# A change to a kernel

A Trainium2 kernel in Tile for eight cores. Each change is traced through the code before it is run; then its result is given, and at the end why.

## The inputs

From the reference program:

~~~python
kernel_name = 'mk_seq_postln_d1_jaxref_r8_1ee1c7'
~~~

The reference program's inputs, by name, type and shape, before any split over the cores:

~~~text
L0_attn_x: bfloat16 [16, 256, 128]
L0_attn_Wq: bfloat16 [128, 128]
L0_attn_Wk: bfloat16 [128, 128]
L0_attn_Wv: bfloat16 [128, 128]
L0_attn_Wo: bfloat16 [128, 128]
L0_attn_bo: bfloat16 [128]
L0_ffn_ln1_g: bfloat16 [128]
L0_ffn_ln1_b: bfloat16 [128]
L0_ffn_ln2_g: bfloat16 [128]
L0_ffn_ln2_b: bfloat16 [128]
L0_ffn_wq: bfloat16 [128, 128]
L0_ffn_bq: bfloat16 [128]
L0_ffn_wk: bfloat16 [128, 128]
L0_ffn_bk: bfloat16 [128]
L0_ffn_wv: bfloat16 [128, 128]
L0_ffn_bv: bfloat16 [128]
L0_ffn_wo: bfloat16 [128, 128]
L0_ffn_bo: bfloat16 [128]
L0_ffn_gate_w: bfloat16 [128, 8]
L0_ffn_gate_b: bfloat16 [8]
L0_ffn_w1: bfloat16 [8, 128, 512]
L0_ffn_b1: bfloat16 [8, 512]
L0_ffn_w2: bfloat16 [8, 512, 128]
L0_ffn_b2: bfloat16 [8, 128]
~~~

## The kernel

This version passes the check below.

~~~python
import contextlib
import numpy as np
from concourse import mybir
BF = mybir.dt.bfloat16
FH = mybir.dt.float16
F32 = mybir.dt.float32
ACTF = mybir.ActivationFunctionType
ALU = mybir.AluOpType
AX = mybir.AxisListType
P = 128
EPS = 1e-5
SCALE = 8.0 ** -0.5
SHIFT = -32.0
BIG = 1e30
def input_shard_spec():
    return {"L0_attn_x": (("core_a", "core_b", "hbm"), None, None)}
def kernel(tc, ins, outs):
    nc = tc.nc
    a = lambda n: ins["L0_attn_" + n]
    f = lambda n: ins["L0_ffn_" + n]
    out = outs[0]
    with contextlib.ExitStack() as st:
        const = st.enter_context(tc.sbuf_pool(name="const", bufs=1))
        work = st.enter_context(tc.sbuf_pool(name="work", bufs=2))
        ppool = st.enter_context(tc.sbuf_pool(name="ppool", bufs=12))
        midp = st.enter_context(tc.sbuf_pool(name="midp", bufs=4))
        psS = st.enter_context(tc.psum_pool(name="psS", bufs=3))
        psO = st.enter_context(tc.psum_pool(name="psO", bufs=2))
        psG = st.enter_context(tc.psum_pool(name="psG", bufs=3))
        ctab = np.zeros((P, 12), np.float32)
        for p in range(P):
            ctab[p, (p // 8) % 4] = 1.0
        ctab[:, 4:12] = 8.0 - np.arange(8)
        ctab_d = nc.inline_tensor(ctab)
        identb = const.tile([P, P], BF, name="identb")
        identh = const.tile([P, P], FH, name="identh")
        for t in (identb, identh):
            nc.gpsimd.memset(t[:], 0.0)
            nc.gpsimd.affine_select(
                out=t[:], in_=t[:], compare_op=ALU.not_equal, fill=1.0, base=0, pattern=[[-1, P]], channel_multiplier=1
            )
        MASK_PE = (0,1,2,3)
        maskneg = const.tile([P, P], BF, name="maskneg")
        nc.gpsimd.memset(maskneg[:], 0.0)
        nc.gpsimd.affine_select(
            out=maskneg[:],
            in_=maskneg[:],
            compare_op=ALU.is_ge,
            fill=-BIG,
            base=0,
            pattern=[[1, P]],
            channel_multiplier=-1,
        )
        wz = const.tile([P, 512], BF, name="wz")
        nc.vector.memset(wz[:].bitcast(F32), 0.0)
        KTq = []
        for b in range(2):
            t = const.tile([P, 4, 256], FH, name=f"KTq{b}")
            nc.vector.memset(t[:].rearrange("p j k -> p (j k)").bitcast(F32), 0.0)
            KTq.append(t)
        x_sb = const.tile([P, 4, P], BF, name="x_sb")
        xv = a("x").rearrange("b (c p) d -> p b c d", p=P)
        nc.sync.dma_start(out=x_sb[:, 0:2, :], in_=xv[:, 0])
        W = {}
        ct = const.tile([P, 12], F32, name="ct")
        for nm, eng in (("Wq", nc.sync), ("Wk", nc.scalar), (None, nc.sync), ("Wv", nc.scalar)):
            if nm is None:
                eng.dma_start(out=ct[:], in_=ctab_d[:, :])
                continue
            W[nm] = const.tile([P, P], BF, name="W_" + nm)
            eng.dma_start(out=W[nm][:], in_=a(nm)[:, :])
        hm, ew = ct[:, 0:4], ct[:, 4:12]
        nc.sync.dma_start(out=x_sb[:, 2:4, :], in_=xv[:, 1])
        W["Wo"] = const.tile([P, P], BF, name="W_Wo")
        nc.sync.dma_start(out=W["Wo"][:], in_=a("Wo")[:, :])
        def row_bc(src, n, name, eng):
            t = const.tile([P, n], BF, name=name)
            eng.dma_start(out=t[:], in_=src.rearrange("(o n) -> o n", o=1).broadcast_to([P, n]))
            return t
        bo_bc = row_bc(a("bo"), P, "bo_bc", nc.sync)
        col = {}
        def ld_col(nm):
            col[nm] = const.tile([P, 1], BF, name="c_" + nm)
            nc.sync.dma_start(out=col[nm][:], in_=f(nm).rearrange("(p o) -> p o", o=1))
        ld_col("ln1_g")
        ld_col("ln1_b")
        for nm in ("wk", "wq", "wv", "wo"):
            W[nm] = const.tile([P, P], BF, name="W_" + nm)
            nc.sync.dma_start(out=W[nm][:], in_=f(nm)[:, :])
            if nm == "wk":
                ld_col("bk")
            if nm == "wq":
                ld_col("bq")
        bv_bc = row_bc(f("bv"), P, "bv_bc", nc.sync)
        bof_bc = row_bc(f("bo"), P, "bof_bc", nc.sync)
        ld_col("ln2_g")
        ld_col("ln2_b")
        gb_bc = row_bc(f("gate_b"), 8, "gb_bc", nc.sync)
        gw = const.tile([P, 8], BF, name="gw")
        nc.sync.dma_start(out=gw[:], in_=f("gate_w")[:, :])
        w1 = const.tile([P, 8, 512], BF, name="w1")
        w2 = const.tile([P, 8, 4, P], BF, name="w2")
        b2 = const.tile([8, P], BF, name="b2")
        V = {}
        for L in range(2):
            for b in range(2):
                V[L, b] = const.tile([P, 2, 16, 9], FH, name=f"V{L}{b}")
                nc.gpsimd.memset(V[L, b][:, :, :, 8:9], 1.0)
        ones = const.tile([P, P], BF, name="ones")
        nc.gpsimd.memset(ones[:], 1.0 / P)
        mhalf = const.tile([P, 4], F32, name="mhalf")
        nc.gpsimd.memset(mhalf[:], -0.5)
        nc.sync.dma_start(out=b2[:], in_=f("b2")[:, :])
        b1r = const.tile([32, P], BF, name="b1r")
        nc.sync.dma_start(out=b1r[:], in_=f("b1").rearrange("e (c f) -> (e c) f", f=P))
        for q in range(4):
            nc.sync.dma_start(out=w1[:, 2 * q : 2 * q + 2], in_=f("w1")[2 * q : 2 * q + 2].rearrange("e h f -> h e f"))
            nc.sync.dma_start(
                out=w2[:, 2 * q : 2 * q + 2], in_=f("w2")[2 * q : 2 * q + 2].rearrange("e (c f) h -> f e c h", f=P)
            )
        ohp = []
        for u in range(4):
            t = const.tile([P, P], BF, name=f"ohp{u}")
            nc.gpsimd.memset(t[:], 0.0)
            ohp.append(t)
        def mm(o, l, r, start=True, stop=True):
            nc.tensor.matmul(o, l, r, start=start, stop=stop, skip_group_check=True)
        def transposed(src, ident, dt, n):
            ps = psG.tile([P, n, P], dt, name="tp", tag="G")
            for t in range(n):
                nc.tensor.transpose(ps[:, t, :], src[:, t, :], ident[:])
            return ps[:].rearrange("p t q -> p (t q)")
        quad = [slice(32 * j, 32 * j + 32) for j in range(4)]
        QK = {}
        def qkv0(b, hT):
            QT = work.tile([P, 256], FH, name="QT", tag="QT")
            QTm = work.tile([P, 4, 256], FH, name="QTm", tag="QTm")
            pq = psG.tile([P, 256], F32, name="q", tag="G")
            mm(pq[:], W["Wq"][:], hT[:])
            pk = psG.tile([P, 256], F32, name="k", tag="G")
            mm(pk[:], W["Wk"][:], hT[:])
            nc.vector.tensor_copy(QT[:], pq[:])
            if b == 0:
                for j in range(4):
                    nc.scalar.activation(KTq[b][quad[j], j], pk[quad[j]], ACTF.Copy)
                for i in range(4):
                    nc.vector.tensor_scalar(QTm[:, i], QT[:], hm[:, i : i + 1], None, ALU.mult)
            else:
                KT = work.tile([P, 256], FH, name="KT", tag="KT")
                nc.vector.tensor_copy(KT[:], pk[:])
                nc.vector.tensor_copy(KTq[b][quad[0], 0], KT[quad[0]])
                for i in range(4):
                    nc.vector.tensor_scalar(QTm[:, i], QT[:], hm[:, i : i + 1], None, ALU.mult)
                for j in range(1, 4):
                    nc.vector.tensor_copy(KTq[b][quad[j], j], KT[quad[j]])
            QK[0, b] = (QTm, KTq[b])
            yield
            pv = psG.tile([P, 2, P], F32, name="vps", tag="G")
            for t in range(2):
                mm(pv[:, t], hT[:, t * P : (t + 1) * P], W["Wv"][:])
            nc.vector.tensor_copy(V[0, b][:, :, :, 0:8], pv[:].rearrange("p t (h d) -> p t h d", d=8))
            yield
        def qkv1(b, t, hT):
            if t == 0:
                QK[1, b] = (work.tile([P, 4, 256], FH, name="QTm1", tag="QTm1"), KTq[b])
            QTm = QK[1, b][0]
            ts = slice(t * P, (t + 1) * P)
            pqk = psG.tile([P, 2, P], F32, name="qk", tag="G")
            mm(pqk[:, 1], W["wk"][:], hT[:, ts])
            mm(pqk[:, 0], W["wq"][:], hT[:, ts])
            KT = work.tile([P, P], FH, name="KT1", tag="KT1")
            nc.vector.tensor_scalar(KT[:], pqk[:, 1], col["bk"][:], None, ALU.add)
            QT = work.tile([P, P], FH, name="QT1", tag="QT1")
            nc.vector.tensor_scalar(QT[:], pqk[:, 0], col["bq"][:], None, ALU.add)
            nc.vector.tensor_copy(KTq[b][quad[0], 0, ts], KT[quad[0]])
            for j in range(1, 4):
                nc.gpsimd.tensor_copy(KTq[b][quad[j], j, ts], KT[quad[j]])
            for i in range(4):
                nc.vector.tensor_scalar(QTm[:, i, ts], QT[:], hm[:, i : i + 1], None, ALU.mult)
            yield
            pv = psG.tile([P, P], F32, name="vps", tag="G")
            mm(pv[:], ones[:], bv_bc[:], stop=False)
            mm(pv[:], hT[:, ts], W["wv"][:], start=False)
            o_ap = V[1, b][:, t, :, 0:8]
            src = pv[:].rearrange("p (h d) -> p h d", d=8)
            if b == 0:
                nc.scalar.activation(o_ap, src, ACTF.Copy)
            else:
                nc.vector.tensor_copy(o_ap, src)
            yield
        recs = const.tile([P, 8, 16], F32, name="recs")
        nrec = [0]
        def normalize(O, nq):
            n0 = nrec[0]
            nrec[0] = (n0 + nq) % 8
            rec = recs[:, n0 : n0 + nq]
            nc.vector.reciprocal(rec, O[:, :, :, 8])
            ctx = work.tile([P, nq, P], FH, name="ctx", tag="ctx")
            for t in range(nq):
                nc.vector.tensor_tensor(
                    ctx[:, t].rearrange("p (h d) -> p h d", d=8),
                    O[:, t, :, 0:8],
                    rec[:, t].unsqueeze(2).broadcast_to([P, 16, 8]),
                    ALU.mult,
                )
            return ctx
        def proj_out(ret, ctx, n, wo, res, bias):
            ps = psG.tile([P, n, P], F32, name="po", tag="G")
            for t in range(n):
                mm(ps[:, t], *res(t), start=(t == 0), stop=False)
                mm(ps[:, t], ones[:], bias[:], start=False, stop=False)
            ctxT = work.tile([P, n * P], FH, name="ctxT", tag="ctxT")
            nc.vector.tensor_copy(ctxT[:], transposed(ctx, identh, FH, n))
            yield
            for t in range(n):
                mm(ps[:, t], ctxT[:, t * P : (t + 1) * P], wo[:], start=False)
            ret.append(ps)
            yield
        def ln_stats(y, n):
            mv = work.tile([P, n, 2], F32, name="mv", tag="mv")
            for t in range(n):
                bn = work.tile([P, 6], F32, name="bn", tag="bn")
                nc.vector.bn_stats(bn[:], y[:, t])
                nc.vector.bn_aggr(mv[:, t], bn[:])
            return mv
        def exps(S, **kw):
            Pt = ppool.tile([P, 4, P], BF, name="Pt", tag="Pt")
            nc.scalar.activation(Pt[:].rearrange("p c q -> p (c q)"), S[:], ACTF.Exp, scale=SCALE, **kw)
            return Pt
        def causal(v, pat):
            nc.gpsimd.affine_select(
                out=v, in_=v, compare_op=ALU.is_ge, fill=0.0, base=0, pattern=pat + [[1, P]], channel_multiplier=-1
            )
        OO, PP = {}, {}
        def S_step(s, part=None):
            L, v = divmod(s, 8) if s < 8 else (1, s - 8)
            u, j = divmod(v, 4)
            b = u if L == 0 else u // 2
            qt = u % 2
            QTm, Kq = QK[L, b]
            tiles = PP.setdefault(s, {})
            if L == 0:
                src = [(kt, q) for kt, q in ((0, 0), (0, 1), (1, 1))]
            else:
                src = [(kt, qt) for kt in range(2)]
            for n, (kt, q) in enumerate(src):
                if part is not None and n != part:
                    continue
                S = psS.tile([P, 512], F32, name="S", tag="S")
                on_pe = L == 0 and kt == q and s in MASK_PE
                if on_pe:
                    mm(S[:], identb[:], maskneg[:].unsqueeze(1).broadcast_to([P, 4, P]), stop=False)
                mm(S[:], Kq[:, j, kt * P : (kt + 1) * P], QTm[:, :, q * P : (q + 1) * P], start=not on_pe)
                if L == 0:
                    Pt = exps(S)
                    if kt == q and not on_pe:
                        causal(Pt[:], [[0, 4]])
                else:
                    Pt = exps(S, bias=SHIFT)
                tiles[n] = Pt
        def warm(rhs=None):
            rhs = wz[:] if rhs is None else rhs
            t = psS.tile([P, 512], F32, name="warm", tag="S")
            n = rhs.shape[-1]
            mm(t[:, 0:n], rhs[:, 0:P], rhs)
        def PV_step(s, part=None):
            L, v = divmod(s, 8) if s < 8 else (1, s - 8)
            u, j = divmod(v, 4)
            b = u if L == 0 else u // 2
            Vt = V[L, b]
            T = PP[s]
            for t in range(2) if L == 0 else range(1):
                if part is not None and t != part:
                    continue
                key = (0, u, t) if L == 0 else (1, u)
                if j == 0:
                    OO[key] = psO.tile([P, 1, 16, 9], F32, name="O", tag="O")
                O = OO[key]
                for i in range(4):
                    h = 4 * j + i
                    if L == 0 and t == 0:
                        mm(O[:, 0, h], T[0][:, i], Vt[:, 0, h])
                    else:
                        lo, hi = (1, 2) if L == 0 else (0, 1)
                        mm(O[:, 0, h], T[lo][:, i], Vt[:, 0, h], stop=False)
                        mm(O[:, 0, h], T[hi][:, i], Vt[:, 1, h], start=False)
        live = {}
        x1s, lows = [None] * 2, {}
        def stage_a(b):
            xT = work.tile([P, 256], BF, name="xT", tag="xT")
            live["x"] = xT[:]
            nc.vector.tensor_copy(xT[:], transposed(x_sb[:, 2 * b : 2 * b + 2], identb, BF, 2))
            yield
            yield from qkv0(b, xT)
        def stage_c(b, t):
            ctx = normalize(OO[0, b, t], 1)
            ret = []
            yield from proj_out(ret, ctx, 1, W["Wo"], lambda _: (identb[:], x_sb[:, 2 * b + t]), bo_bc)
            ps = ret[0]
            if t == 0:
                lows[b] = (
                    work.tile([P, 2, 2], F32, name="mvc", tag="mvc"),
                    work.tile([P, 2], F32, name="q", tag="q"),
                    work.tile([P, 2], F32, name="r", tag="r"),
                    work.tile([P, 2, P], FH, name="xh", tag="xh"),
                    work.tile([P, 256], FH, name="hT", tag="hT"),
                )
            mv, q, r, xh, hT = lows[b]
            bn = work.tile([P, 6], F32, name="bn", tag="bn")
            nc.vector.bn_stats(bn[:], ps[:, 0])
            nc.vector.bn_aggr(mv[:, t], bn[:])
            nc.vector.tensor_scalar(q[:, t : t + 1], mv[:, t, 1:2], 1.0 + EPS, EPS * EPS, ALU.mult, ALU.add)
            nc.gpsimd.tensor_tensor(r[:, t : t + 1], q[:, t : t + 1], mhalf[:, 0:1], ALU.pow)
            nc.vector.tensor_scalar(xh[:, t], ps[:, 0], mv[:, t, 0:1], r[:, t : t + 1], ALU.subtract, ALU.mult)
            ts = slice(t * P, (t + 1) * P)
            nc.vector.tensor_scalar(
                hT[:, ts],
                transposed(xh[:, t : t + 1], identh, FH, 1),
                col["ln1_g"][:],
                col["ln1_b"][:],
                ALU.mult,
                ALU.add,
            )
            live["xh"], live["hT"] = xh[:, t], hT[:, ts]
            yield
            yield from qkv1(b, t, hT)
        def stage_c2(b):
            mv, q, r, xh, _ = lows[b]
            r0 = work.tile([P, 2], F32, name="r0", tag="r0")
            nc.vector.tensor_scalar(r0[:], mv[:, :, 1], EPS, None, ALU.add)
            nc.gpsimd.tensor_tensor(r0[:], r0[:], mhalf[:, 0:2], ALU.pow)
            nc.gpsimd.tensor_tensor(r[:], r[:], q[:], ALU.mult)
            nc.gpsimd.tensor_tensor(r0[:], r0[:], r[:], ALU.mult)
            x1 = const.tile([P, 2, P], FH, name=f"x1_{b}")
            for t in range(2):
                (nc.vector if b == 0 else nc.gpsimd).tensor_scalar(x1[:, t], xh[:, t], r0[:, t : t + 1], None, ALU.mult)
            x1s[b] = x1
        def rstd(mv):
            r = work.tile([P, 1], F32, name="r2", tag="r2")
            nc.vector.tensor_scalar(r[:], mv[:, 0, 1:2], EPS, None, ALU.add)
            nc.gpsimd.tensor_tensor(r[:], r[:], mhalf[:, 0:1], ALU.pow)
            return r
        G = {}
        def stage_e(u):
            b, qt = u // 2, u % 2
            ctx = normalize(OO[1, u], 1)
            ret = []
            yield from proj_out(ret, ctx, 1, W["wo"], lambda t: (identh[:], x1s[b][:, qt]), bof_bc)
            ps = ret[0]
            mv = ln_stats(ps, 1)
            r = rstd(mv)
            xh = work.tile([P, 1, P], FH, name="xh2", tag="xh2")
            nc.vector.tensor_scalar(xh[:, 0], ps[:, 0], mv[:, 0, 0:1], r[:], ALU.subtract, ALU.mult)
            x12 = const.tile([P, P], FH, name=f"x12{u}")
            nc.vector.tensor_tensor(x12[:], ps[:, 0], x1s[b][:, qt], ALU.add)
            hT = const.tile([P, P], FH, name=f"h2T{u}")
            nc.vector.tensor_scalar(
                hT[:], transposed(xh, identh, FH, 1), col["ln2_g"][:], col["ln2_b"][:], ALU.mult, ALU.add
            )
            ohT = const.tile([P, P], BF, name=f"ohT{u}")
            G[u] = (hT, ohp[u], ohT, x12)
            yield
            lg = psG.tile([P, 8], F32, name="lgp", tag="G")
            mm(lg[:], ones[:], gb_bc[:], stop=False)
            mm(lg[:], hT[:], gw[:], start=False)
            mx = work.tile([P, 1], F32, name="mx", tag="mx")
            nc.vector.tensor_reduce(out=mx[:], in_=lg[:], axis=AX.X, op=ALU.max)
            cand = work.tile([P, 8], F32, name="cand", tag="cand")
            nc.vector.scalar_tensor_tensor(cand[:], lg[:], mx[:], ew, ALU.is_ge, ALU.mult)
            mx2 = work.tile([P, 1], F32, name="mx2", tag="mx2")
            nc.vector.tensor_reduce(out=mx2[:], in_=cand[:], axis=AX.X, op=ALU.max)
            nc.vector.tensor_scalar(ohp[u][:, 0:8], cand[:], mx2[:], None, ALU.is_equal)
            yield
            nc.vector.tensor_copy(ohT[:], transposed(ohp[u][:].unsqueeze(1), identb, BF, 1))
            yield
        ON_DVE = {0: (0, 2, 4, 6), 1: (0, 3, 6), 2: (0, 3, 6), 3: (0, 3, 6)}
        b1T = const.tile([P, 8, 4], F32, name="b1T")
        nb1 = const.tile([P, 8, 4], BF, name="nb1")
        b1b = const.tile([P, 8, 4], BF, name="b1b")
        cst = {}
        cstT = {}
        for k in (0, 1):
            cst[k] = const.tile([P, P], FH, name=f"cst{k}")
            nc.gpsimd.memset(cst[k][:], 0.0)
            cstT[k] = const.tile([P, 8], FH, name=f"cstT{k}")
            nc.gpsimd.memset(cstT[k][:], 0.0)
        def b1_consts():
            ps = psG.tile([P, 32], BF, name="b1ps", tag="G")
            nc.tensor.transpose(ps[:], b1r[:], identb[0:32, 0:32])
            nc.vector.tensor_copy(b1T[:].rearrange("p e c -> p (e c)"), ps[:])
            nc.gpsimd.tensor_copy(b1b[:], b1T[:])
            nc.gpsimd.tensor_scalar(nb1[:], b1T[:], -1.0, None, ALU.mult)
        def moe_consts():
            pc = psG.tile([P, 8], F32, name="pc", tag="G")
            for e in range(8):
                for fc in range(4):
                    mm(pc[:, e : e + 1], w2[:, e, fc], b1b[:, e, fc : fc + 1], start=(e + fc == 0), stop=(fc == 3))
            nc.vector.tensor_copy(cstT[0][:, 0:7:2], pc[:, 0:7:2])
            nc.vector.tensor_copy(cstT[1][:, 0:7:3], pc[:, 0:7:3])
            yield
            for k in (0, 1):
                pt = psG.tile([8, P], FH, name="pt", tag="G")
                nc.tensor.transpose(pt[:], cstT[k][:], identh[:])
                nc.vector.tensor_tensor(cst[k][0:8], pt[:], b2[:], ALU.add)
            yield
        yms = {}
        mids, Ys = {}, {}
        def Z_step(k):
            u, e = divmod(k, 8)
            hT = G[u][0]
            z = psS.tile([P, 512], F32, name="z", tag="S")[:].rearrange("p (c t) -> p c t", c=4)
            for fc in range(4):
                mm(z[:, fc], w1[:, e, fc * P : (fc + 1) * P], hT[:], start=(fc == 0))
            mid = midp.tile([P, 4, P], BF, name="mid", tag="mid")
            if e in ON_DVE[u]:
                nc.vector.tensor_tensor(mid[:], z, nb1[:, e].unsqueeze(2).broadcast_to([P, 4, P]), ALU.max)
            else:
                for fc in range(4):
                    nc.scalar.activation(mid[:, fc], z[:, fc], ACTF.Relu, bias=b1T[:, e, fc : fc + 1])
            mids[k] = mid
        def D_step(k):
            u, e = divmod(k, 8)
            if e == 0:
                yms[u] = work.tile([P, 8, P], FH, name="ym", tag="ym")
            if e % 4 == 0:
                Ys[u] = psO.tile([P, 4, P], F32, name="Y", tag="O")
            Y, mid = Ys[u], mids.pop(k)
            for fc in range(4):
                mm(Y[:, e % 4], mid[:, fc], w2[:, e, fc], start=(e % 4 == 0 and fc == 0), stop=(fc == 3))
            if e % 4 == 3:
                g = e // 4
                oh = G[u][1]
                nc.vector.tensor_tensor(
                    yms[u][:, 4 * g : 4 * g + 4], Y[:], oh[:, 4 * g : 4 * g + 4].unsqueeze(2).broadcast_to([P, 4, P]), ALU.mult
                )
        def moe_out(u, hT, oh, ohT, x12, o):
            ym = yms[u]
            fin = psG.tile([P, P], F32, name="fin", tag="G")
            mm(fin[:], identh[:], x12[:], stop=False)
            mm(fin[:], ohT[:], cst[0 if u == 0 else 1][:], start=False, stop=False)
            for e in range(8):
                mm(fin[:], identh[:], ym[:, e], start=False, stop=(e == 7))
            mv = ln_stats(fin[:].unsqueeze(1), 1)
            r = rstd(mv)
            nc.vector.tensor_scalar(o, fin[:], mv[:, 0, 0:1], r[:], ALU.subtract, ALU.mult)
        o_tiles = []
        for u in range(4):
            o_tiles.append(const.tile([P, 1, P + 2 if u == 1 else P], BF, name=f"o_{u}"))
        okc = o_tiles[1][:, 0, P : P + 1]
        nc.gpsimd.memset(o_tiles[1][:, 0, P:], 1.0)
        def safe_check():
            clip = work.tile([P, P], F32, name="clip", tag="clip")
            rv = recs[:].rearrange("p t h -> p (t h)")
            nc.gpsimd.tensor_scalar(clip[:], rv, 1.0 / BIG, BIG, ALU.max, ALU.min)
            ok = work.tile([P, P], BF, name="ok", tag="ok")
            nc.vector.tensor_tensor(ok[:], clip[:], rv, ALU.is_equal)
            nc.vector.tensor_reduce(out=okc, in_=ok[:], axis=AX.X, op=ALU.min)
        gens = {"a0": stage_a(0), "a1": stage_a(1), **{f"c{b}{t}": stage_c(b, t) for b in range(2) for t in range(2)}}
        for u in range(4):
            gens[f"e{u}"] = stage_e(u)
        gens["mc"] = moe_consts()
        def run(prog):
            for tok in prog.split():
                if tok in gens:
                    next(gens[tok])
                elif tok[0] == "S":
                    n = tok[1:].rstrip("abc")
                    for part in tok[1 + len(n) :] or [None]:
                        S_step(int(n), part and "abc".index(part))
                elif tok[0] == "W":
                    n, _, k = tok[1:].partition(".")
                    for _ in range(int(n)):
                        warm(live[k] if k else None)
                elif tok[0] == "P":
                    n = tok[1:].rstrip("ab")
                    PV_step(int(n), "ab".index(tok[-1]) if len(n) < len(tok) - 1 else None)
                elif tok[0] == "Z":
                    Z_step(int(tok[1:]))
                elif tok[0] == "D":
                    D_step(int(tok[1:]))
                elif tok[0] == "f":
                    u = int(tok[1:])
                    moe_out(u, *G[u], o_tiles[u][:, 0, 0:P])
                elif tok == "x0" or tok == "x1":
                    stage_c2(int(tok[1]))
                elif tok == "ck":
                    safe_check()
                elif tok == "b1c":
                    b1_consts()
                elif tok == "c32":
                    for nm in ("bk", "bq"):
                        t = const.tile([P, 1], F32, name="c32_" + nm)
                        nc.gpsimd.tensor_copy(t[:], col[nm][:])
                        col[nm + "32"] = t
                else:
                    raise ValueError(tok)
        with tc.manual_schedule(engines={mybir.EngineType.PE}):
            run("W4 a0 a0 W2.x S0a S1a a0 a1 S2a P0a S3a P1a a1")
        run("c32 S0b S0c P2a S1b S1c P3a S2b P0b c00 S2c a1 S3b P1b S3c c00 P2b S4a S4b P3b c00 c01 S4c S5a c00 S5b c01 S5c c00 P4a S6a P4b c01")
        run("S6b P5a S6c P5b c01 S7a P6a S7b P6b c01 S7c S8a S9a P7a S10a P7b S11a")
        run("c10 S8b c10 S9b c11 P8 S10b c10 P9 S11b c11 c10 P10 c10 c11 P11 S12 c11 c11 b1c x0")
        run("S13 P12 S14 e0 e0 P13 x1 S15 P14 S16 P15 e0 e0 S17 P16 e1 e1 e0")
        run("S18 P17 Z0 S19 Z1 D0 P18 e1 e1 S20 Z2 D1 P19 e2 e2 e1 S21 Z3 D2 P20 mc mc S22 Z4 D3 P21")
        run("S23 Z5 D4 P22 e2 e2 P23 Z6 D5 e3 e3 e2 Z7 D6 Z8 D7 Z9 D8 Z10 D9 e3 e3 Z11 D10 Z12 D11 e3 Z13 D12")
        run("Z14 D13 Z15 D14 Z16 D15 f0 Z17 ck D16 Z18 D17 f1")
        run("Z19 D18 Z20 D19 Z21 D20 Z22 D21 Z23 D22 Z24 D23 Z25 D24 Z26 D25 f2")
        run("Z27 D26 Z28 D27 Z29 D28 Z30 D29 Z31 D30 D31 f3")
        def exact_attention(L, b):
            QTm, Kq = QK[L, b]
            Vt = V[L, b]
            Os = []
            for qt in range(2):
                O = psO.tile([P, 1, 16, 9], F32, name="Ox", tag="O")
                Os.append(O)
                for h in range(16):
                    j, i = divmod(h, 4)
                    S = psS.tile([P, 512], F32, name="S", tag="S")
                    mm(S[:, 0:256], QTm[:, i, qt * P : (qt + 1) * P], Kq[:, j, :])
                    sb = work.tile([P, 256], F32, name="sb", tag="sb")
                    nc.vector.tensor_copy(sb[:], S[:, 0:256])
                    if L == 0:
                        nc.gpsimd.affine_select(
                            out=sb[:],
                            in_=sb[:],
                            compare_op=ALU.is_ge,
                            fill=-BIG,
                            base=qt * P,
                            pattern=[[-1, 256]],
                            channel_multiplier=1,
                        )
                    m = work.tile([P, 1], F32, name="rm", tag="rm")
                    nc.vector.tensor_reduce(out=m[:], in_=sb[:], axis=AX.X, op=ALU.max)
                    nb = work.tile([P, 1], F32, name="nb", tag="nb")
                    nc.vector.tensor_scalar(nb[:], m[:], -SCALE, None, ALU.mult)
                    pe = work.tile([P, 2, P], BF, name="pe", tag="pe")
                    nc.scalar.activation(
                        pe[:].rearrange("p c k -> p (c k)"), sb[:], ACTF.Exp, scale=SCALE, bias=nb[:]
                    )
                    pT = work.tile([P, 256], BF, name="pT", tag="pT")
                    nc.vector.tensor_copy(pT[:], transposed(pe, identb, BF, 2))
                    o = O[:, 0, h]
                    mm(o, pT[:, 0:P], Vt[:, 0, h], stop=False)
                    mm(o, pT[:, P : 2 * P], Vt[:, 1, h], start=False)
            return Os
        ov = out.rearrange("(r b) (c p) d -> b c p r d", b=2, p=P)
        def gather(tiles, nm):
            ev = [const.tile([P, 8, t.shape[-1]], BF, name=f"{nm}{u}") for u, t in enumerate(tiles)]
            with tc.collective(replica_groups=[list(range(8))], shared_outs=[e[:] for e in ev], sems=4) as cc:
                for u in range(4):
                    cc.remote_dma_broadcast_einops(
                        ev[u][:], tiles[u][:, 0], remote_sem=cc.sems[u], repeat="R p f -> S p R f"
                    )
                for u in range(4):
                    cc.wait_inc(cc.sems[u], 16, acquire=[ev[u][:]])
            for u in range(4):
                nc.sync.dma_start(out=ov[u // 2, u % 2], in_=ev[u][:, :, 0:P])
            return ev
        ev = gather(o_tiles, "ev")
        pf = psG.tile([1, 8], F32, name="pf", tag="G")
        mm(pf[:], ones[:, 0:1], ev[1][:, :, P])
        mn = work.tile([1, 1], F32, name="mn", tag="mn")
        nc.vector.tensor_reduce(out=mn[:], in_=pf[:], axis=AX.X, op=ALU.min)
        flag = work.tile([1, 1], mybir.dt.int32, name="flag", tag="flag")
        nc.vector.tensor_scalar(flag[:], mn[:], 1.0, None, ALU.not_equal)
        unsafe = nc.values_load(flag[:], min_val=0, max_val=1)
        with tc.If(unsafe > 0, preferred_fallthrough_block=False):
            xo = [const.tile([P, 1, P], BF, name=f"xo_{u}") for u in range(4)]
            for b in range(2):
                for _ in stage_a(b):
                    pass
                Os = exact_attention(0, b)
                for t in range(2):
                    OO[0, b, t] = Os[t]
                    for _ in stage_c(b, t):
                        pass
                stage_c2(b)
                Os = exact_attention(1, b)
                for qt in range(2):
                    OO[1, 2 * b + qt] = Os[qt]
                    for _ in stage_e(2 * b + qt):
                        pass
            for u in range(4):
                for k in range(8 * u, 8 * u + 8):
                    Z_step(k)
                    D_step(k)
                moe_out(u, *G[u], xo[u][:, 0])
            gather(xo, "xev")
~~~

## The check

Each version is built for the chip and then run in the instruction-level simulator with its race detector on. The run must end, and the outputs must be finite and agree with the reference within bounds. A version can fail by a data race, a semaphore race, a deadlock, NaN or inf, wrong values, a read of memory that it has not written, or a refusal by the build. The simulator fills memory that was never written with NaN and refuses most reads of bytes that still belong to an earlier tile. Tile gives a tile its slot at its first write; tiles of one tag take their slots in the order in which the code first writes them, while other ready work may be reordered; a deadlock over slots is found when the kernel is built.

## Change 1, to the kernel above

~~~diff
--- before.py
+++ after.py
@@ -497,11 +497,10 @@
         with tc.manual_schedule(engines={mybir.EngineType.PE}):
             run("W4 a0 a0 W2.x S0a S1a a0 a1 S2a P0a S3a P1a a1")
         run("c32 S0b S0c P2a S1b S1c P3a S2b P0b c00 S2c a1 S3b P1b S3c c00 P2b S4a S4b P3b c00 c01 S4c S5a c00 S5b c01 S5c c00 P4a S6a P4b c01")
-        run("S6b P5a S6c P5b c01 S7a P6a S7b P6b c01 S7c S8a S9a P7a S10a P7b S11a")
-        run("c10 S8b c10 S9b c11 P8 S10b c10 P9 S11b c11 c10 P10 c10 c11 P11 S12 c11 c11 b1c x0")
-        run("S13 P12 S14 e0 e0 P13 x1 S15 P14 S16 P15 e0 e0 S17 P16 e1 e1 e0")
-        run("S18 P17 Z0 S19 Z1 D0 P18 e1 e1 S20 Z2 D1 P19 e2 e2 e1 S21 Z3 D2 P20 mc mc S22 Z4 D3 P21")
-        run("S23 Z5 D4 P22 e2 e2 P23 Z6 D5 e3 e3 e2 Z7 D6 Z8 D7 Z9 D8 Z10 D9 e3 e3 Z11 D10 Z12 D11 e3 Z13 D12")
+        run("S6b P5a S6c P5b c01 S7a P6a S7b P6b c01 S7c S8a P7a S9a P7b c10 S10a c11 S11a")
+        run("c10 S8b c11 S9b c10 P8 S10b c11 P9 c10 S11b c11 P10 c10 x0 S12 c11 P11 e0 S13 e0 P12 b1c S14 P13 e0 S15 P14 x1 e0 S16 P15 e0")
+        run("S17 e1 P16 e1 e1 Z0 S18 e1 P17 e1 Z1 D0 S19")
+        run("P18 Z2 D1 S20 Z3 D2 e2 P19 S21 e2 Z4 D3 P20 S22 Z5 D4 mc mc P21 S23 e2 e2 Z6 D5 P22 e2 Z7 D6 P23 Z8 D7 e3 e3 Z9 D8 e3 e3 Z10 D9 e3 Z11 D10 Z12 D11 Z13 D12")
         run("Z14 D13 Z15 D14 Z16 D15 f0 Z17 ck D16 Z18 D17 f1")
         run("Z19 D18 Z20 D19 Z21 D20 Z22 D21 Z23 D22 Z24 D23 Z25 D24 Z26 D25 f2")
         run("Z27 D26 Z28 D27 Z29 D28 Z30 D29 Z31 D30 D31 f3")
~~~

### Trace

1. The diff has one hunk, which replaces five `run(...)` strings by four.
   - Replaced line 1: `P7a`, `S9a`, `P7b`, `c10`, `S10a`, `c11`, `S11a` are interleaved. It touches psO tag "O" (2 slots), psG tag "G" (3), psS tag "S" (3) and ppool "Pt" (12).
   - Replaced line 2: `c10` and `c11` alternate; `x0`, the first two `e0`, `b1c` and `x1` move. It touches G, O, `x1s` and `b1T`.
   - Replaced line 3: the `e1` steps, `Z0`, `Z1`, `D0`; `Y` takes tag "O".
   - Replaced line 4: `Z2`..`Z13`, `D1`..`D12`, `P18`..`P23`, `e2`, `e3` and `mc` are reordered.
   No shapes, pools or semaphores change.

2. Are the generator counts intact? `stage_c` has two yields in `proj_out`, one after `hT` and two in `qkv1`: five. New tokens: `c01` has three in the unchanged line plus two; `c10` five; `c11` five. `stage_e` has two plus three yields, five: `e0`, `e1`, `e2` and `e3` have five each. `mc` has two. No `next` is called on an exhausted generator.

3. Is each S step fed? `S8a` reads `QK[1, 0]`, set by the fourth `c00`, in the unchanged line. `S8b` reads the second key tile, written by the fourth `c01`, which follows `P5b`. `S16` (u=2, b=1) needs the fourth `c10` (after `P9`) and the fourth `c11` (after `S11b`); both precede it. `KTq[1]` is overwritten only after `S7c`, its last layer 0 reader, so trace order gives the right dependency.

4. Do the moved names exist at first use? `x0` reads `lows[0]`, complete after the third `c01`; the first `e0` follows `x0`. `x1` follows the third steps of `c10` and `c11`, and precedes `e2`. `Z0` reads `G[0]`, set by the third `e0`, and `b1T`, filled by `b1c`; both come earlier. `f0` follows `mc mc`. These close.

5. Can G deadlock? In the `c10`/`c11` stretch the first writes run po10, tp, po11, tp, tp, tp up to and including the third steps. Two `po` tiles stay live, and the third slot serves each short `tp`, whose reader is the `ctxT` copy or the `hT` op. The third steps free both `po` tiles. No cycle shows. Pt holds two tiles per layer 1 step with at most a few steps outstanding, below 12.

6. Does each normalize follow the last PV step of its tile? `PV_step` for s≥8 uses `u, j = divmod(s - 8, 4)`, and j=3 writes heads 12..15 through `h = 4 * j + i`.
   - Layer 0, b=1: `P7a` precedes `c10`, and `P7b` precedes `c11`.
   - u=0: `P8`..`P11`, then the first `e0` right after `P11`.
   - u=1: `P12`..`P15`, then `S17 e1`.
   - u=3: `P20`..`P23`, then `Z8 D7 e3`.
   - u=2: `P16`..`P19`. The new text reads `P18 Z2 D1 S20 Z3 D2 e2 P19 S21 e2`. The first `e2` comes before `P19`.

7. Follow the first `e2`. It runs `ctx = normalize(OO[1, u], 1)` with u=2. `OO[(1, 2)]` was created by `P16` and has heads 0..11 from `P16`, `P17`, `P18`. `nc.vector.reciprocal(rec, O[:, :, :, 8])` reads all 16 denominators, and the multiply reads all 16 heads. A head is 9 floats, 36 bytes, so bytes 432..575 of the 576 per partition are read before any matmul writes them under this tile. The old text had `P19 e2 e2`.

8. Could reordering save it? The read is traced first, so `P19` becomes a later write that must wait behind it. PE lies outside `manual_schedule` here, but a dependency on an earlier read cannot be turned round.

9. What is in those bytes? Tag "O" order: O(1,0), O(1,1), O(1,2), then Y at `D0`. O(1,2) needs the slot that O(1,0) gives up after the first `e0`, so bytes 432..575 hold O(1,0)'s heads 12..15. They belong to an earlier tile, and the check refuses such a read. Finite stale values would otherwise have flowed into wrong outputs, but the refusal comes earlier.

10. Does tag "O" stall first? Y(0,0) takes O(1,1)'s slot after the first `e1`. `P20` takes a slot freed by `D3` or by the end of `P19`, both earlier in text. No slot cycle stands ahead of the read.

11. Weighing: step 6's misplaced `e2` is certain on every schedule; the other moves close. The forecast is a refused read of O(1,2)'s heads 12..15 in `normalize`, ahead of any wrong value.

Verdict before the run: it reads memory that it has not written, or goes out of bounds (chance of passing: 3 in 100).

### Result

The version read memory that it had not written, or went out of bounds.

~~~text
concourse.bass_interp.WorkerFailure: Worker process crashed during simulation: 1 (exit code 1), 2 (exit code 1), 3 (exit code 1), 4 (exit code 1), 5 (exit code 1), 6 (exit code 1), 7 (exit code 1), 8 (exit code 1)
Worker 1 raised RuntimeError: Attempt to read data for psum tensor O_897 (id: 93) accessed memory that's potentially conflicting with
- O_656 (line 277, id: 64)
(The other workers' errors are in this exception's `raised`, and on stderr.)
~~~

## Trying a fix

Steps 6 to 9 found this fault: the first `e2` precedes `P19`. `O_897` (id 93) is the tile being read, likely O(1,2); `O_656` (line 277, id 64) is the conflicting earlier one, likely O(1,0). `P19` must come before that `e2`.

~~~diff
--- before.py
+++ after.py
@@ -501,5 +501,5 @@
         run("c10 S8b c11 S9b c10 P8 S10b c11 P9 c10 S11b c11 P10 c10 x0 S12 c11 P11 e0 S13 e0 P12 b1c S14 P13 e0 S15 P14 x1 e0 S16 P15 e0")
         run("S17 e1 P16 e1 e1 Z0 S18 e1 P17 e1 Z1 D0 S19")
-        run("P18 Z2 D1 S20 Z3 D2 e2 P19 S21 e2 Z4 D3 P20 S22 Z5 D4 mc mc P21 S23 e2 e2 Z6 D5 P22 e2 Z7 D6 P23 Z8 D7 e3 e3 Z9 D8 e3 e3 Z10 D9 e3 Z11 D10 Z12 D11 Z13 D12")
+        run("P18 Z2 D1 S20 Z3 D2 P19 e2 S21 e2 Z4 D3 P20 S22 Z5 D4 mc mc P21 S23 e2 e2 Z6 D5 P22 e2 Z7 D6 P23 Z8 D7 e3 e3 Z9 D8 e3 e3 Z10 D9 e3 Z11 D10 Z12 D11 Z13 D12")
         run("Z14 D13 Z15 D14 Z16 D15 f0 Z17 ck D16 Z18 D17 f1")
         run("Z19 D18 Z20 D19 Z21 D20 Z22 D21 Z23 D22 Z24 D23 Z25 D24 Z26 D25 f2")
~~~

`P19` writes heads 12 to 15 before `normalize` reads them; the other units already have this order. Generator counts stay at five. In tag "O", `D3` ends a Y before `P20`, and the first `e2` frees a slot before `D4`. In tag "G", the `po` of `e2` is held across `mc mc`, which leaves two slots for short tiles. A hidden slot stall remains the small risk. Chance of passing: 92 in 100.

The patched version passed the check.

The run confirms that placing `P19` before the first `e2` gives a build, a clean run and agreeing outputs; the patched version was not run on a chip. The patch cures the fault by having heads 12 to 15 written before they are read. Only the early start of the first `e2` ahead of `P19` is given up. The other units show no further place to mend.

## Why change 1 failed

The rule, from the stated check, is that most reads of bytes still belonging to an earlier tile are refused, as this one was. Tile derives dependencies from the traced accesses, so a later write cannot supply an earlier read. The starting kernel was protected by `P19 e2 e2`.

A chip would not escape the fault (not run): the Trainium skill's PSUM page says clearing has_written leaves data in place, so unit 2 would get stale context for four heads and its result would be wrong.

The trace in hindsight. The forecast was right. Step 6 decided it by setting each first `normalize` against the last PV step of its tile, and step 7 gave the correct bytes: 12 × 36 = 432 to 16 × 36 = 576. Step 1 is false in "the first two `e0`" move: replaced line 2 now holds all five `e0`, and all five changed place; step 2's count of five was right. Step 4 is false in saying that `Z0` reads `b1T`: e=0 is in `ON_DVE[0]`, so `Z0` reads `nb1`, which `b1c` also fills, and the order drawn there still holds. Step 9 inferred from slot order that the old owner was O(1,0); the message's two ids agree with it, if they count PSUM tiles in creation order: the tokens from `P8` up to, but not including, `P16` create exactly 29. The doubt about slot deadlock in steps 5 and 10 is settled for the build: the failing version reached simulation, and the patched version, with the same token sequence but for `P19`, passed.

To carry over. When a schedule string of tokens is reordered, list for each consumer of a tile that several tokens fill every token that writes a part it reads, and check that the last of them stands before the consumer's first step.
